# Value projection moved to PSUM slot 2 after the output stage, with VectorE placing it directly into `v_aug`

A Trainium2 kernel in raw Bass, reviewed for correctness before it was run.

## The reference

~~~python
import numpy as np
import jax
import jax.numpy as jnp
def _softmax(x, axis=-1):
    return jax.nn.softmax(x, axis=axis)
def _gelu(x):
    return jax.nn.gelu(x, approximate=True)
def _silu(x):
    return jax.nn.silu(x)
def _sigmoid(x):
    return jax.nn.sigmoid(x)
def _layernorm(x, axis=-1, eps=1e-05):
    m = jnp.mean(x, axis=axis, keepdims=True)
    v = jnp.var(x, axis=axis, keepdims=True)
    return (x - m) / jnp.sqrt(v + eps)
def _scatter_add(tgt, idx, src, axis=0):
    return tgt.at[idx].add(src)
def _segment_sum(src, seg, n):
    return jax.ops.segment_sum(src, seg, n)
kernel_name = 'mk_audio_tower_d1_tok_aud1d512_r4_2396b3'
def setup_inputs(seed: int=0):
    np.random.seed(seed)
    _w = jnp.asarray
    def _rec_inputs():
        import jax
        import jax.numpy as jnp
        _rk = jax.random.key(seed)
        x = -0.000928989 + 1.00043 * jax.random.normal(jax.random.fold_in(_rk, 1), (32, 2048), jnp.float32)
        return x
    x = _rec_inputs()
    def _L0_tok_setup():
        import jax, jax.numpy as jnp
        import numpy as np
        SEG_LEN = 48
        STRIDE = SEG_LEN // 2
        CURVATURE = 1.0
        BALL_EPS = 0.004
        MIN_NORM = 1e-15
        key = jax.random.key(seed)
        k1, k2, k3 = jax.random.split(key, 3)
        B, L, D = (128, 2048, 128)
        x_raw = jax.random.normal(k1, (B, L), dtype=jnp.float32)
        W = jax.random.normal(k2, (SEG_LEN, D), dtype=jnp.float32) * (1.0 / np.sqrt(SEG_LEN))
        b = jax.random.normal(k3, (D,), dtype=jnp.float32) * 0.01
        effective_scale = jnp.ones((1,), dtype=jnp.float32)
        return {'x_raw': x_raw, 'W': W, 'b': b, 'effective_scale': effective_scale}
    _L0_tok_all = _L0_tok_setup()
    _L0_tok_in = {k: v for k, v in _L0_tok_all.items() if k in ('W', 'b', 'effective_scale')}
    del _L0_tok_all
    def _L0_attn_setup():
        import jax, jax.numpy as jnp
        import numpy as np
        B, N, C = (4, 256, 128)
        HEADS, DIM_HEAD = (8, 64)
        DIM_E, DIM_S, DIM_H = (64, 64, 32)
        INNER = HEADS * DIM_HEAD
        def _sqdist(a, b):
            an = jnp.sum(a * a, -1)
            bn = jnp.sum(b * b, -1)
            return an[..., :, None] + bn[..., None, :] - 2.0 * jnp.einsum('bhnd,bhmd->bhnm', a, b)
        key = jax.random.key(seed)
        ks = jax.random.split(key, 10)
        s = 0.02
        return {'x': jax.random.normal(ks[0], (B, N, C), jnp.float32), 'w_qkv': jax.random.normal(ks[1], (3 * INNER, C), jnp.float32) * s, 'w_proj': jax.random.normal(ks[2], (C, INNER), jnp.float32) * s, 'b_proj': jnp.zeros((C,), jnp.float32), 'w_e': jax.random.normal(ks[3], (DIM_E, DIM_HEAD), jnp.float32) * s, 'b_e': jax.random.normal(ks[4], (DIM_E,), jnp.float32) * s, 'w_s': jax.random.normal(ks[5], (DIM_S, DIM_HEAD), jnp.float32) * s, 'b_s': jax.random.normal(ks[6], (DIM_S,), jnp.float32) * s, 'w_h': jax.random.normal(ks[7], (DIM_H, DIM_HEAD), jnp.float32) * s, 'b_h': jax.random.normal(ks[8], (DIM_H,), jnp.float32) * s, 'alpha': jnp.float32(1.0), 'beta': jnp.float32(1.0), 'gamma': jnp.float32(1.0), 'temperature': jnp.float32(1.0)}
    _L0_attn_all = _L0_attn_setup()
    _L0_attn_in = {k: v for k, v in _L0_attn_all.items() if k in ('w_qkv', 'w_proj', 'b_proj', 'w_e', 'b_e', 'w_s', 'b_s', 'w_h', 'b_h', 'alpha', 'beta', 'gamma', 'temperature')}
    del _L0_attn_all
    def _L0_ffn_setup():
        import jax, jax.numpy as jnp
        import numpy as np
        B, T, D = (4, 2048, 128)
        E, F, CAP = (8, 512, 1024)
        key = jax.random.key(seed)
        ks = jax.random.split(key, 6)
        s = 0.02
        return {'x': jax.random.normal(ks[0], (B, T, D), dtype=jnp.float32), 'Wr': jax.random.normal(ks[1], (D, E), dtype=jnp.float32) * s, 'W1': jax.random.normal(ks[2], (E, D, F), dtype=jnp.float32) * s, 'b1': jax.random.normal(ks[3], (E, F), dtype=jnp.float32) * s, 'W2': jax.random.normal(ks[4], (E, F, D), dtype=jnp.float32) * s, 'b2': jax.random.normal(ks[5], (E, D), dtype=jnp.float32) * s}
    _L0_ffn_all = _L0_ffn_setup()
    _L0_ffn_in = {k: v for k, v in _L0_ffn_all.items() if k in ('Wr', 'W1', 'b1', 'W2', 'b2')}
    del _L0_ffn_all
    return {'x': x, 'L0_tok_W': _L0_tok_in['W'], 'L0_tok_b': _L0_tok_in['b'], 'L0_tok_effective_scale': _L0_tok_in['effective_scale'], 'L0_attn_w_qkv': _L0_attn_in['w_qkv'], 'L0_attn_w_proj': _L0_attn_in['w_proj'], 'L0_attn_b_proj': _L0_attn_in['b_proj'], 'L0_attn_w_e': _L0_attn_in['w_e'], 'L0_attn_b_e': _L0_attn_in['b_e'], 'L0_attn_w_s': _L0_attn_in['w_s'], 'L0_attn_b_s': _L0_attn_in['b_s'], 'L0_attn_w_h': _L0_attn_in['w_h'], 'L0_attn_b_h': _L0_attn_in['b_h'], 'L0_attn_alpha': _L0_attn_in['alpha'], 'L0_attn_beta': _L0_attn_in['beta'], 'L0_attn_gamma': _L0_attn_in['gamma'], 'L0_attn_temperature': _L0_attn_in['temperature'], 'L0_ffn_Wr': _L0_ffn_in['Wr'], 'L0_ffn_W1': _L0_ffn_in['W1'], 'L0_ffn_b1': _L0_ffn_in['b1'], 'L0_ffn_W2': _L0_ffn_in['W2'], 'L0_ffn_b2': _L0_ffn_in['b2']}
def reference(x, L0_tok_W, L0_tok_b, L0_tok_effective_scale, L0_attn_w_qkv, L0_attn_w_proj, L0_attn_b_proj, L0_attn_w_e, L0_attn_b_e, L0_attn_w_s, L0_attn_b_s, L0_attn_w_h, L0_attn_b_h, L0_attn_alpha, L0_attn_beta, L0_attn_gamma, L0_attn_temperature, L0_ffn_Wr, L0_ffn_W1, L0_ffn_b1, L0_ffn_W2, L0_ffn_b2):
    import jax
    import jax.numpy as jnp
    def _L0_tok_ref(x_raw, W, b, effective_scale):
        import jax, jax.numpy as jnp
        import numpy as np
        SEG_LEN = 48
        STRIDE = SEG_LEN // 2
        CURVATURE = 1.0
        BALL_EPS = 0.004
        MIN_NORM = 1e-15
        B, L = x_raw.shape
        seg_len, D = W.shape
        N = (L - seg_len) // STRIDE + 1
        idx = jnp.arange(N)[:, None] * STRIDE + jnp.arange(seg_len)[None, :]
        segs = x_raw[:, idx]
        z = jnp.einsum('bnl,ld->bnd', segs, W) + b
        scale = jnp.tanh(effective_scale[0])
        u = z * scale
        sqrt_c = jnp.sqrt(jnp.float32(CURVATURE))
        u_norm = jnp.maximum(jnp.linalg.norm(u, axis=-1, keepdims=True), MIN_NORM)
        y = jnp.tanh(sqrt_c * u_norm) * u / (sqrt_c * u_norm)
        y_norm = jnp.maximum(jnp.linalg.norm(y, axis=-1, keepdims=True), MIN_NORM)
        maxnorm = (1.0 - BALL_EPS) / sqrt_c
        y = jnp.where(y_norm > maxnorm, y / y_norm * maxnorm, y)
        return y
    def _L0_attn_ref(x, w_qkv, w_proj, b_proj, w_e, b_e, w_s, b_s, w_h, b_h, alpha, beta, gamma, temperature):
        import jax, jax.numpy as jnp
        import numpy as np
        B, N, C = (4, 256, 128)
        HEADS, DIM_HEAD = (8, 64)
        DIM_E, DIM_S, DIM_H = (64, 64, 32)
        INNER = HEADS * DIM_HEAD
        def _sqdist(a, b):
            an = jnp.sum(a * a, -1)
            bn = jnp.sum(b * b, -1)
            return an[..., :, None] + bn[..., None, :] - 2.0 * jnp.einsum('bhnd,bhmd->bhnm', a, b)
        Bx, Nx, Cx = x.shape
        dh = w_e.shape[1]
        H = w_qkv.shape[0] // 3 // dh
        qkv = x @ w_qkv.T
        q, k, v = jnp.split(qkv, 3, axis=-1)
        to_heads = lambda t: t.reshape(Bx, Nx, H, dh).transpose(0, 2, 1, 3)
        q, k, v = (to_heads(q), to_heads(k), to_heads(v))
        eq, ek = (q @ w_e.T + b_e, k @ w_e.T + b_e)
        sq, sk = (q @ w_s.T + b_s, k @ w_s.T + b_s)
        sq = sq / jnp.maximum(jnp.linalg.norm(sq, axis=-1, keepdims=True), 1e-12)
        sk = sk / jnp.maximum(jnp.linalg.norm(sk, axis=-1, keepdims=True), 1e-12)
        hq, hk = (jnp.tanh(q @ w_h.T + b_h), jnp.tanh(k @ w_h.T + b_h))
        dE = jnp.sqrt(jnp.maximum(_sqdist(eq, ek), 1e-12))
        sim = jnp.einsum('bhnd,bhmd->bhnm', sq, sk)
        dS = jnp.arccos(jnp.clip(sim, -1.0 + 1e-06, 1.0 - 1e-06))
        un = jnp.sum(hq * hq, -1)
        vn = jnp.sum(hk * hk, -1)
        dns = jnp.maximum(_sqdist(hq, hk), 0.0)
        denom = (1.0 - un)[..., :, None] * (1.0 - vn)[..., None, :]
        arg = jnp.maximum(1.0 + 2.0 * dns / (denom + 1e-08), 1.0 + 1e-06)
        dH = jnp.arccosh(arg)
        sp = jax.nn.softplus
        D = sp(alpha) * dE + sp(beta) * dS + sp(gamma) * dH
        attn = jax.nn.softmax(-D / sp(temperature), axis=-1)
        out = jnp.einsum('bhnm,bhmd->bhnd', attn, v)
        out = out.transpose(0, 2, 1, 3).reshape(Bx, Nx, H * dh)
        return out @ w_proj.T + b_proj
    def _L0_ffn_ref(x, Wr, W1, b1, W2, b2):
        import jax, jax.numpy as jnp
        import numpy as np
        B, T, D = (4, 2048, 128)
        E, F, CAP = (8, 512, 1024)
        Bb, Tt, Dd = x.shape
        N = Bb * Tt
        C = min(CAP, N)
        x_flat = x.reshape(N, Dd)
        logits = x_flat @ Wr
        probs = jax.nn.softmax(logits, axis=0)
        vals, idx = jax.lax.top_k(probs.T, C)
        selected = x_flat[idx]
        h = jax.nn.gelu(jnp.einsum('ecd,edf->ecf', selected, W1) + b1[:, None, :], approximate=False)
        out_e = jnp.einsum('ecf,efd->ecd', h, W2) + b2[:, None, :]
        weighted = vals[..., None] * out_e
        output = jnp.zeros_like(x_flat).at[idx.reshape(-1)].add(weighted.reshape(-1, Dd))
        return output.reshape(Bb, Tt, Dd)
    h = _L0_tok_ref(x, L0_tok_W, L0_tok_b, L0_tok_effective_scale)
    h = h + _L0_attn_ref(_layernorm(h, axis=-1), L0_attn_w_qkv, L0_attn_w_proj, L0_attn_b_proj, L0_attn_w_e, L0_attn_b_e, L0_attn_w_s, L0_attn_b_s, L0_attn_w_h, L0_attn_b_h, L0_attn_alpha, L0_attn_beta, L0_attn_gamma, L0_attn_temperature)
    h = h + _L0_ffn_ref(_layernorm(h, axis=-1), L0_ffn_Wr, L0_ffn_W1, L0_ffn_b1, L0_ffn_W2, L0_ffn_b2)
    return h
_drawn_inputs = setup_inputs
def setup_inputs(seed=0):
    import zlib
    import numpy as np
    out = dict(_drawn_inputs(seed))
    spreads = {'L0_attn_b_proj': (0.0, 0.1)}
    factors = {'L0_tok_b': 5.509,
     'L0_attn_w_e': 8.0,
     'L0_attn_b_e': 64.0,
     'L0_attn_w_s': 18.783,
     'L0_attn_b_s': 64.0,
     'L0_attn_w_h': 6.771,
     'L0_attn_b_h': 8.0,
     'L0_ffn_Wr': 8.0,
     'L0_ffn_W1': 8.0,
     'L0_ffn_b1': 64.0,
     'L0_ffn_W2': 8.0,
     'L0_ffn_b2': 64.0}
    for name, (base, spread) in spreads.items():
        noise = np.random.default_rng([zlib.crc32(name.encode()), seed]).standard_normal(out[name].shape)
        drawn = base * np.exp(spread * noise) if base else spread * noise
        out[name] = jnp.asarray(drawn.astype(out[name].dtype))
    for name, factor in factors.items():
        out[name] = (out[name] * factor).astype(out[name].dtype)
    return out
~~~

## The kernel before

This version passed the check below.

Parts that the change does not touch are left out, as marked.

~~~python
from contextlib import ExitStack
from types import SimpleNamespace
import numpy as np
import concourse.bass as bass
from concourse import mybir
F32 = mybir.dt.float32
I32 = mybir.dt.int32
ALU = mybir.AluOpType
ACT = mybir.ActivationFunctionType
AX = mybir.AxisListType.X
P = 128
SEG, STRIDE = 48, 24
BALL_EPS, MIN_NORM = 0.004, 1e-15
HEADS, DH = 8, 64
DE, DS, DHY = 64, 64, 32
FEAT = DE + DS + DHY
LN_EPS = 1e-5
TINY = 2.0 ** -60
SIM_MAX = float(np.float32(1.0 - 1e-6))
ARG_MIN_HALF = float((np.float32(1.0 + 1e-6) - np.float32(1.0)) / 2)
NORM_SHIFT = 20
TOP = 1024
TB = 384
SET_SQRT, SET_LN_EXP, SET_ATAN_TANH = "sqrt_and_others", "natural_log_exp_and_others", "sigmoid_and_others"
def tower(nc, x, tok_W, tok_b, effective_scale, w_qkv, w_proj, b_proj, w_e, b_e, w_s, b_s, w_h, b_h,
          alpha, beta, gamma, temperature, Wr, W1, b1, W2, b2, out):
    B, L = x.shape
    D = tok_W.shape[1]
    N = (L - SEG) // STRIDE + 1
    T = B * N
    E, _, F = W1.shape
    NT = T // P
    NB = T // TB
    TPB = TB // P
    FC = F // P
    PAIRS = B // 2
    W2N = 2 * N
    INNER = HEADS * DH
    assert D == P and T == NT * P and T == NB * TB and B % 8 == 0 and P % E == 0
    h2_dram = nc.dram_tensor("h2_scratch", (T, D), F32, kind="Internal").ap()
    with ExitStack() as ctx:
        banks = [ctx.enter_context(nc.psum_tensor(f"slot{k}", [P, 2, 512], F32)) for k in range(4)]
        h2 = ctx.enter_context(nc.sbuf_tensor("h2", [P, NT, D], F32))
        ident = ctx.enter_context(nc.sbuf_tensor("ident", [P, P], F32))
        h2_saved = ctx.enter_context(nc.semaphore("h2_saved"))
        dims = SimpleNamespace(B=B, L=L, D=D, N=N, T=T, E=E, F=F, NT=NT, NB=NB, TPB=TPB, FC=FC,
                               PAIRS=PAIRS, W2N=W2N, INNER=INNER)
# ... lines 48 to 50 left out
def embed_and_attend(nc, dims, banks, ident, h2_dram, h2_saved, x, tok_W, tok_b, effective_scale,
                     w_qkv, w_proj, b_proj, w_e, b_e, w_s, b_s, w_h, b_h, alpha, beta, gamma, temperature):
    B, D, N, PAIRS, W2N, INNER = dims.B, dims.D, dims.N, dims.PAIRS, dims.W2N, dims.INNER
    L = dims.L
    QT = HEADS // 2
    HT = HEADS // 4
    CH = 4
    with ExitStack() as ctx:
        def sb(name, shape, dt=F32):
            return ctx.enter_context(nc.sbuf_tensor(name, shape, dt))
# ... lines 61 to 68 left out
        seg_w = sb("seg_w", [SEG + 1, D])
        w_heads = sb("w_heads", [DH, 2 * HEADS, D])
        w_es = sb("w_es", [DE + DS, DH])
        w_hy = sb("w_hy", [DHY, DH])
        w_v = sb("w_v", [P, 4, D])
        w_p = sb("w_p", [P, INNER])
        featT = sb("featT", [DH, FEAT])
        comp_e = sb("comp_e", [P, 2 * HEADS * DE])
        comp_s = sb("comp_s", [P, 2 * HEADS * DS])
        comp_h = sb("comp_h", [P, 2 * HEADS * DHY])
        w_vT = sb("w_vT", [P, INNER])
        w_pT = sb("w_pT", [P, 4, D])
        be2 = sb("be2", [P, 1])
# ... lines 82 to 97 left out
        xn = sb("xn", [N, 2, D])
        xT = sb("xT", [P, W2N])
        eq, eq_sq, ek_sq = (sb(n, [P, QT, W2N]) for n in ("eq", "eq_sq", "ek_sq"))
        ek_m2 = sb("ek_m2", [P, QT, 2, W2N])
        s_raw = sb("s_raw", [P, 2, QT, W2N])
        s_sq = sb("s_sq", [P, 2, QT, W2N])
        s_inv = sb("s_inv", [P, 2, QT, W2N])
        sq_n = sb("sq_n", [P, QT, W2N])
        sk_n = sb("sk_n", [P, QT, 2, W2N])
        hqk = sb("hqk", [P, 2, HT, W2N])
        hq_sq = sb("hq_sq", [P, HT, W2N])
        one_un = sb("one_un", [P, HT, W2N])
        hk_m2 = sb("hk_m2", [P, HT, 4, W2N])
        hk_sq4 = sb("hk_sq4", [P, HT, 4, W2N])
        hk_den = sb("hk_den", [P, HT, 4, W2N])
        v_new = sb("v_new", [N, 2, INNER])
        v_aug = sb("v_aug", [N, 2, HEADS, DH + 1])
        esb, csb, den, mq, rden, dist, su, sh, hs, hr, attnT = (
            sb(n, [N, 2, HEADS * N]) for n in ("esb", "csb", "den", "mq", "rden", "dist", "su", "sh", "hs",
                                               "hr", "attnT"))
        dmin = sb("dmin", [N, 2 * HEADS])
        rsum = sb("rsum", [N, 2, HEADS])
        o_tok = [sb(f"o_tok{k}", [N, HEADS, DH]) for k in range(2)]
        oT = [sb(f"oT{k}", [P, 4, N]) for k in range(2)]
        hres = sb("hres", [N, 2, D])
        h2_out = sb("h2_out", [N, 2, D])
        names = """ident_zero ident_ready consts_set picks_set seg_loaded seg_w_loaded weights_loaded
            params_loaded seg_turned segT_ready z_filled u_ready stats_ready ones_set stat_step stat_root softplus_step
            c_ready scale_ready
            w_turned featT_ready wvp_turned wvp_ready comp_filled comp_ready
            xn_ready xT_filled xT_ready eq_filled eq_ready eq_squared ek_filled ek_squared ek_ready
            sqf_filled sqf_ready skf_filled skf_ready s_squared snq_filled snk_filled s_norm_ready
            s_inv_step s_inv_ready sn_ready hf_filled hf_ready hq_squared un_filled un_ready hk_spread
            hk_squared hk_den_ready v_filled v_read v_placed e_filled e_read s_filled s_read
            hden_filled den_ready hdns_filled mq_ready rden_step rden_ready mq_scaled q_ready
            dist_rooted su_rooted sh_rooted hs_rooted hr_rooted w_step w_ready t_ready atan_ready g_ready
            log_ready dist_h dist_hs dmin_ready dist_shifted exp_ready attn_turned attnT_ready
            pv_filled rsum_ready o_ready o_turned oT_ready proj_filled hres_ready h2_ready
            """.split()
        s = SimpleNamespace(**{n: ctx.enter_context(nc.semaphore(n)) for n in names})
        seg_freed = [ctx.enter_context(nc.semaphore(f"seg_freed{k}")) for k in range(2)]
        seg_in = [ctx.enter_context(nc.semaphore(f"seg_in{k}")) for k in range(2)]
        block = ctx.enter_context(nc.Block())
        CHUNKS = B // CH
        COMP = [(g, min(3, 2 * HEADS - g)) for g in range(0, 2 * HEADS, 3)]
        COMP_AT = [(2, 0), (2, 1), (3, 0), (3, 1), (1, 1), (0, 0)]
        @block.sync
        def _(sp):
# ... lines 146 to 155 left out
            with sp.Fori(1, CHUNKS // 2) as i:
                for k in range(2):
                    sp.wait_ge(seg_freed[k], i)
                    load_seg(2 * i + k, k)
            sp.dma_start(w_heads[:], w_qkv[0:2 * INNER, :].rearrange("(g d) c -> d g c", d=DH)).then_inc(s.weights_loaded, 16)
            sp.dma_start(w_v[:], w_qkv[2 * INNER:3 * INNER, :].rearrange("(k p) c -> p k c", p=P)).then_inc(s.weights_loaded, 16)
            sp.dma_start(w_p[:], w_proj).then_inc(s.weights_loaded, 16)
            sp.dma_start(w_es[0:DE, :], w_e).then_inc(s.weights_loaded, 16)
# ... lines 164 to 175 left out
        WEIGHTS = 16 * 15
        PARAMS = 16 * 5
        @block.gpsimd
        def _(pool):
# ... lines 180 to 186 left out
            pool.memset(quarter[:], 0.25).then_inc(s.consts_set, 1)
            pool.memset(v_aug[:, :, :, DH:DH + 1], 1.0).then_inc(s.consts_set, 1)
            pool.memset(shift_bias[:], float(NORM_SHIFT * np.log(2.0) / 2)).then_inc(s.consts_set, 1)
            def features(nxt):
                pool.wait_ge(s.eq_ready, nxt + 1)
                pool.wait_ge(s.e_filled, 2 * nxt)
                pool.tensor_tensor(eq_sq[:], eq[:], eq[:], ALU.mult).then_inc(s.eq_squared, 1)
                pool.wait_ge(s.sqf_ready, nxt + 1)
                pool.wait_ge(s.snq_filled, nxt)
                pool.tensor_tensor(s_sq[:, 0], s_raw[:, 0], s_raw[:, 0], ALU.mult).then_inc(s.s_squared, 1)
                pool.wait_ge(s.skf_ready, nxt + 1)
                pool.wait_ge(s.snk_filled, nxt)
                pool.tensor_tensor(s_sq[:, 1], s_raw[:, 1], s_raw[:, 1], ALU.mult).then_inc(s.s_squared, 1)
            def hyperbolic_features(nxt):
                pool.wait_ge(s.hk_spread, 4 * nxt + 4)
                pool.wait_ge(s.hdns_filled, 2 * nxt)
                pool.wait_ge(s.hk_den_ready, HT * nxt)
                pool.tensor_tensor(hk_sq4[:], hk_m2[:], hk_m2[:], ALU.mult).then_inc(s.hk_squared, 1)
            def place_values(nxt):
                pool.wait_ge(s.v_read, nxt + 1)
                pool.wait_ge(s.pv_filled, 2 * nxt)
                pool.tensor_copy(v_aug[:, :, :, 0:DH].rearrange("n b h d -> n (b h) d"),
                                 v_new[:].rearrange("n b (h d) -> n (b h) d", d=DH)).then_inc(s.v_placed, 1)
            def scale_mq(nxt):
                pool.wait_ge(s.mq_ready, 2 * nxt + 2)
                pool.wait_ge(s.rden_ready, nxt + 1)
                pool.tensor_tensor(mq[:], mq[:], rden[:], ALU.mult).then_inc(s.mq_scaled, 1)
            def add_roots(cur):
                pool.wait_ge(s.hs_rooted, cur + 1)
                pool.wait_ge(s.hr_rooted, cur + 1)
                pool.tensor_tensor(hs[:], hs[:], hr[:], ALU.add).then_inc(s.g_ready, 1)
            def tangent(cur):
                pool.wait_ge(s.su_rooted, cur + 1)
                pool.wait_ge(s.w_ready, cur + 1)
                pool.tensor_tensor(su[:], su[:], sh[:], ALU.mult).then_inc(s.t_ready, 1)
            features(0)
            hyperbolic_features(0)
            place_values(0)
            scale_mq(0)
            with pool.Fori(0, PAIRS - 1) as p:
                add_roots(p)
                features(p + 1)
                tangent(p)
                hyperbolic_features(p + 1)
                place_values(p + 1)
                scale_mq(p + 1)
            add_roots(PAIRS - 1)
            tangent(PAIRS - 1)
        @block.tensor
        def _(pe):
            pe.wait_ge(s.ident_ready, 1)
            pe.wait_ge(s.seg_w_loaded, 32)
            with pe.Fori(0, CHUNKS // 2) as i:
                for k in range(2):
                    pe.wait_ge(seg_in[k], 16 * i + 16)
                    pe.wait_ge(s.segT_ready, 2 * i + k)
                    for j in range(CH):
                        last = pe.matmul(banks[k][0:SEG, 0, j * N:(j + 1) * N], seg[k][:, j, :], ident[0:N, 0:N],
                                         start=True, stop=True)
                    last.then_inc(seg_freed[k], 1)
                    pe.wait_ge(s.segT_ready, 2 * i + k + 1)
                    pe.wait_ge(s.u_ready, 2 * i + k)
                    for j in range(CH):
                        last = pe.matmul(banks[2 + k][0:N, 0, j * D:(j + 1) * D], segT[k][:, j * N:(j + 1) * N],
                                         seg_w[:], start=True, stop=True)
                    last.then_inc(s.z_filled, 1)
            pe.wait_ge(s.weights_loaded, WEIGHTS)
            pe.wait_ge(s.segT_ready, CHUNKS)
            pe.wait_ge(s.u_ready, CHUNKS)
            pe.transpose(banks[0][0:DH, 0, 0:P], w_es[:], ident[:])
            pe.transpose(banks[0][0:DH, 0, P:FEAT], w_hy[:], ident[0:DHY, 0:DHY]).then_inc(s.w_turned, 1)
            for k in range(4):
                pe.transpose(banks[0][:, 1, k * P:(k + 1) * P], w_v[:, k, :], ident[:])
# ... lines 260 to 263 left out
            for (g0, n), (sl, bk) in zip(COMP, COMP_AT):
                for j in range(n):
                    last = pe.matmul(banks[sl][:, bk, j * FEAT:(j + 1) * FEAT], w_heads[:, g0 + j, :], featT[:],
                                     start=True, stop=True)
                last.then_inc(s.comp_filled, 1)
            pe.wait_ge(s.comp_ready, len(COMP))
            pe.wait_ge(s.wvp_ready, 2)
            pe.wait_ge(s.picks_set, 16)
            def four(slot, comp, t0):
                for j in range(4):
                    last = pe.matmul(slot[:, j // 2, (j % 2) * W2N:(j % 2 + 1) * W2N],
                                     comp[:, (t0 + j) * P:(t0 + j + 1) * P], xT[:], start=True, stop=True)
                return last
            def features(nxt):
# ... lines 278 to 280 left out
                for j in range(2):
                    last = pe.transpose(sl[:, 0, j * N:(j + 1) * N], xn[:, j, :], ident[0:N, 0:N])
                last.then_inc(s.xT_filled, 1)
                pe.wait_ge(s.xT_ready, nxt + 1)
                pe.wait_ge(s.mq_ready, 2 * nxt)
                four(banks[1], comp_e, 0).then_inc(s.eq_filled, 1)
                four(banks[2], comp_e, QT).then_inc(s.ek_filled, 1)
                four(banks[3], comp_s, 0).then_inc(s.sqf_filled, 1)
                four(banks[0], comp_s, QT).then_inc(s.skf_filled, 1)
                pe.wait_ge(s.eq_ready, nxt + 1)
                for j in range(2):
                    last = pe.matmul(banks[1][0:N, j, 0:INNER], xT[:, j * N:(j + 1) * N], w_vT[:], start=True, stop=True)
                last.then_inc(s.v_filled, 1)
                pe.wait_ge(s.ek_ready, 2 * nxt + 2)
                pe.wait_ge(s.sqf_ready, nxt + 1)
                for side, signal in enumerate((s.snq_filled, s.snk_filled)):
                    pe.wait_ge(s.s_squared, 2 * nxt + side + 1)
                    for j in range(2):
                        last = pe.matmul(banks[2 + side][:, j, 0:2 * W2N], block64[:], s_sq[:, side, 2 * j:2 * j + 2, :],
                                         start=True, stop=True)
                    last.then_inc(signal, 1)
            def pair_out(sl, j, half):
                return sl[0:N, j, half * W2N:(half + 1) * W2N]
            def euclid_and_sphere(nxt):
                pe.wait_ge(s.eq_squared, nxt + 1)
                pe.wait_ge(s.ek_squared, nxt + 1)
                pe.wait_ge(s.skf_ready, nxt + 1)
                pe.wait_ge(s.v_read, nxt + 1)
                for b in range(2):
                    sl = banks[b]
                    tok = slice(b * N, (b + 1) * N)
                    for j in range(2):
                        for h in range(2):
                            o = sl[0:N, j, 0:4 * N].rearrange("p (t h m) -> p t h m", t=2, h=2)[:, :, h, :]
                            pe.matmul(o, pick2[:, h, :], ek_sq[:, 2 * j:2 * j + 2, tok], start=(h == 0),
                                      stop=False, skip_group_check=True)
                        for half in range(2):
                            t = 2 * j + half
                            pe.matmul(pair_out(sl, j, half), eq_sq[:, t, tok], pick2[:], start=False, stop=False,
                                      skip_group_check=True)
                            last = pe.matmul(pair_out(sl, j, half), eq[:, t, tok], ek_m2[:, t, :, tok],
                                             start=False, stop=(half == 1), skip_group_check=True)
                    last.then_inc(s.e_filled, 1)
                pe.wait_ge(s.sn_ready, 3 * nxt + 3)
                for b in range(2):
                    tok = slice(b * N, (b + 1) * N)
                    for t in range(QT):
                        last = pe.matmul(pair_out(banks[2 + b], t // 2, t % 2), sq_n[:, t, tok], sk_n[:, t, :, tok],
                                         start=True, stop=True)
                    last.then_inc(s.s_filled, 1)
            def hyperbolic_features(nxt):
                pe.wait_ge(s.e_read, 2 * nxt + 1)
                for side in range(2):
                    for j in range(HT):
                        t = side * HT + j
                        last = pe.matmul(banks[0][:, side, j * W2N:(j + 1) * W2N], comp_h[:, t * P:(t + 1) * P], xT[:],
                                         start=True, stop=True)
                last.then_inc(s.hf_filled, 1)
                pe.wait_ge(s.hq_squared, nxt + 1)
                pe.wait_ge(s.e_read, 2 * nxt + 2)
                pe.matmul(banks[1][:, 0, 0:HT * W2N], block32[:], hq_sq[:], start=True, stop=True).then_inc(s.un_filled, 1)
            def hyperbolic_scores(nxt):
                pe.wait_ge(s.un_ready, nxt + 1)
                pe.wait_ge(s.hk_den_ready, HT * nxt + HT)
                pe.wait_ge(s.s_read, 2 * nxt + 2)
                pe.wait_ge(s.h2_ready, 2 * nxt)
                for b in range(2):
                    tok = slice(b * N, (b + 1) * N)
                    for t in range(HT):
                        last = pe.matmul(banks[2 * b][0:N, t, 0:4 * N], one_un[:, t, tok], hk_den[:, t, :, tok],
                                         start=True, stop=True)
                    last.then_inc(s.hden_filled, 1)
                    for t in range(HT):
                        o = banks[2 * b + 1][0:N, t, 0:4 * N]
                        pe.matmul(o, quarter[:], hk_sq4[:, t, :, tok], start=True, stop=False)
                        pe.matmul(o, hq_sq[:, t, tok], pick4[:], start=False, stop=False)
                        last = pe.matmul(o, hqk[:, 0, t, tok], hk_m2[:, t, :, tok], start=False, stop=True)
                    last.then_inc(s.hdns_filled, 1)
            def output(cur, last_pair=False):
# ... lines 360 to 362 left out
                else:
                    pe.wait_ge(s.s_read, 2 * cur + 4)
                    pe.wait_ge(s.hf_ready, cur + 2)
                    pe.wait_ge(s.un_ready, cur + 2)
                pe.wait_ge(s.exp_ready, cur + 1)
                pe.wait_ge(s.v_placed, cur + 1)
                for b, (kt, kp, kq) in enumerate(((2, 3, 0), (1, 2, 3))):
                    for h in range(HEADS):
# ... lines 371 to 374 left out
                    for h in range(HEADS):
                        last = pe.matmul(banks[kp][0:N, h // 4, (h % 4) * (DH + 1):(h % 4 + 1) * (DH + 1)],
                                         attnT[:, b, h * N:(h + 1) * N], v_aug[:, b, h, :], start=True, stop=True)
                    last.then_inc(s.pv_filled, 1)
                    pe.wait_ge(s.o_ready, 4 * cur + 2 * b + 2)
                    for k in range(4):
                        last = pe.transpose(banks[kq][:, 0, k * N:(k + 1) * N],
                                            o_tok[b][:, 2 * k:2 * k + 2, :].rearrange("p h d -> p (h d)"), ident[0:N, 0:N])
                    last.then_inc(s.o_turned, 1)
                    pe.wait_ge(s.oT_ready, 2 * cur + b + 1)
                    for k in range(4):
                        last = pe.matmul(banks[kq][0:N, 1, 0:D], oT[b][:, k, :], w_pT[:, k, :], start=(k == 0), stop=(k == 3))
                    last.then_inc(s.proj_filled, 1)
            features(0)
            euclid_and_sphere(0)
            hyperbolic_features(0)
            hyperbolic_scores(0)
            with pe.Fori(0, PAIRS - 1) as p:
                features(p + 1)
                euclid_and_sphere(p + 1)
                hyperbolic_features(p + 1)
                output(p)
                hyperbolic_scores(p + 1)
            output(PAIRS - 1, last_pair=True)
        @block.scalar
        def _(act):
            act.wait_ge(s.params_loaded, PARAMS)
            act.activation(scale_t[:], raw5[:, 4:5], ACT.Tanh).then_inc(s.scale_ready, 1)
            act.activation(sp_abs[:], raw5[:, 0:4], ACT.Abs).then_inc(s.softplus_step, 1)
            act.wait_ge(s.softplus_step, 1)
            act.preload_act_table_set(SET_LN_EXP)
            act.activation(sp_abs[:], sp_abs[:], ACT.Exp, scale=-1.0).then_inc(s.softplus_step, 1)
# ... lines 407 to 418 left out
            act.wait_ge(s.w_turned, 1)
            act.copy(featT[:], banks[0][0:DH, 0, 0:FEAT]).then_inc(s.featT_ready, 1)
            act.wait_ge(s.wvp_turned, 1)
            act.copy(w_vT[:], banks[0][:, 1, :]).then_inc(s.wvp_ready, 1)
            act.copy(w_pT[:].rearrange("p k c -> p (k c)"), banks[1][:, 0, :]).then_inc(s.wvp_ready, 1)
            for n, ((g0, m), (sl, bk)) in enumerate(zip(COMP, COMP_AT)):
# ... lines 425 to 440 left out
            def feature_evacuation(nxt):
# ... lines 442 to 444 left out
                act.wait_ge(s.eq_filled, nxt + 1)
                act.wait_ge(s.e_filled, 2 * nxt)
                act.wait_ge(s.eq_squared, nxt)
                act.activation(tiles(eq[:]), pe_out[1], ACT.Identity, bias=be2[:]).then_inc(s.eq_ready, 1)
                act.wait_ge(s.ek_filled, nxt + 1)
                act.activation(tiles(ek_sq[:]), pe_out[2], ACT.Square, bias=be2[:]).then_inc(s.ek_squared, 1)
# ... lines 451 to 474 left out
            def roots(cur):
                act.wait_ge(s.e_read, 2 * cur + 2)
                act.wait_ge(s.attn_turned, 2 * cur)
                act.activation(flat(dist[:]), flat(esb[:]), ACT.Sqrt, scale=c_e2[0:N, :]).then_inc(s.dist_rooted, 1)
                act.wait_ge(s.s_read, 2 * cur + 2)
                act.wait_ge(s.dist_hs, cur)
                act.activation(flat(su[:]), flat(csb[:]), ACT.Sqrt, scale=-0.5, bias=0.5).then_inc(s.su_rooted, 1)
# ... lines 482 to 533 left out
        def _(dve):
# ... lines 535 to 598 left out
            def normalise(nxt):
                dve.wait_ge(s.xT_filled, nxt)
                for j in range(2):
                    b = 2 * nxt + j
                    dve.tensor_scalar(xn[:, j, :], u[:, bass.ds(b, 1), :].rearrange("n b d -> n (b d)"), st["gain"][:, bass.ds(b, 1)],
                                      st["shift"][:, bass.ds(b, 1)], ALU.mult, ALU.add).then_inc(s.xn_ready, 1)
                dve.wait_ge(s.xT_filled, nxt + 1)
                dve.wait_ge(s.hf_filled, nxt)
                dve.wait_ge(s.v_filled, nxt)
                dve.tensor_copy(xT[:], banks[0][:, 0, 0:W2N]).then_inc(s.xT_ready, 1)
            def key_and_value_evacuation(nxt):
                dve.wait_ge(s.ek_squared, nxt + 1)
                dve.wait_ge(s.e_filled, 2 * nxt)
                for h in range(2):
                    r = slice(64 * h, 64 * h + 64)
                    dve.tensor_scalar(ek_m2[r, :, h, :].rearrange("p (j t) w -> p j t w", j=2),
                                      banks[2][r, :, 0:2 * W2N].rearrange("p j (t w) -> p j t w", t=2),
                                      be2[r, :], -2.0, ALU.add, ALU.mult).then_inc(s.ek_ready, 1)
                dve.wait_ge(s.v_filled, nxt + 1)
                dve.wait_ge(s.v_placed, nxt)
                dve.tensor_copy(v_new[:], banks[1][0:N, :, :]).then_inc(s.v_read, 1)
            def guarded_norms(nxt):
                dve.wait_ge(s.sn_ready, 3 * nxt)
                for side, k, signal in ((0, 2, s.snq_filled), (1, 3, s.snk_filled)):
                    dve.wait_ge(signal, nxt + 1)
                    dve.tensor_scalar(tiles(s_inv[:, side]), banks[k][:, :, 0:2 * W2N], 1e-24,
                                      2.0 ** NORM_SHIFT, ALU.max, ALU.mult).then_inc(s.s_norm_ready, 1)
            def unit_features(nxt):
                dve.wait_ge(s.s_inv_ready, nxt + 1)
                dve.wait_ge(s.s_filled, 2 * nxt)
                dve.tensor_tensor(sq_n[:], s_raw[:, 0], s_inv[:, 0], ALU.mult).then_inc(s.sn_ready, 1)
                for h in range(2):
                    r = slice(64 * h, 64 * h + 64)
                    dve.tensor_tensor(sk_n[r, :, h, :], s_raw[r, 1], s_inv[r, 1], ALU.mult).then_inc(s.sn_ready, 1)
            def scores_to_sbuf(nxt):
                dve.wait_ge(s.dist_rooted, nxt)
                for b in range(2):
                    dve.wait_ge(s.e_filled, 2 * nxt + b + 1)
                    dve.tensor_scalar(esb[:, b, :].rearrange("p (j w) -> p j w", j=2), banks[b][0:N, :, 0:4 * N],
                                      1e-12, None, ALU.max).then_inc(s.e_read, 1)
                dve.wait_ge(s.sh_rooted, nxt)
                for b in range(2):
                    dve.wait_ge(s.s_filled, 2 * nxt + b + 1)
                    dve.tensor_scalar(csb[:, b, :].rearrange("p (j w) -> p j w", j=2), banks[2 + b][0:N, :, 0:4 * N],
                                      -SIM_MAX, SIM_MAX, ALU.max, ALU.min).then_inc(s.s_read, 1)
            def hyperbolic_features(nxt):
                dve.wait_ge(s.hf_ready, nxt + 1)
                dve.wait_ge(s.hdns_filled, 2 * nxt)
                dve.wait_ge(s.hk_squared, nxt)
                for h in range(4):
                    r = slice(32 * h, 32 * h + 32)
                    dve.tensor_scalar(hk_m2[r, :, h, :], hqk[r, 1], -2.0, None, ALU.mult).then_inc(s.hk_spread, 1)
                dve.wait_ge(s.un_filled, nxt + 1)
                dve.tensor_scalar(flat(one_un[:]), banks[1][:, 0, 0:HT * W2N], -1.0, 1.0, ALU.mult, ALU.add)\
                   .then_inc(s.un_ready, 1)
                dve.wait_ge(s.hk_squared, nxt + 1)
                for t in range(HT):
                    dve.scalar_tensor_tensor(flat(hk_den[:, t]), flat(hk_sq4[:, t]), -0.25, flat(pick4_32nd[:]),
                                             ALU.mult, ALU.add).then_inc(s.hk_den_ready, 1)
            def hyperbolic_scores(nxt):
                for b in range(2):
# ... lines 660 to 662 left out
                        dve.wait_ge(s.hr_rooted, nxt)
                    dve.tensor_scalar(den[:, b, :].rearrange("p (j w) -> p j w", j=2), banks[2 * b][0:N, :, 0:4 * N],
                                      1e-8, TINY, ALU.add, ALU.max).then_inc(s.den_ready, 1)
                    dve.wait_ge(s.hdns_filled, 2 * nxt + b + 1)
                    dve.wait_ge(s.den_ready, 2 * nxt + b + 1)
                    dve.scalar_tensor_tensor(mq[:, b, :].rearrange("p (j w) -> p j w", j=2),
                                             den[:, b, :].rearrange("p (j w) -> p j w", j=2), TINY,
                                             banks[2 * b + 1][0:N, :, 0:4 * N], ALU.is_gt, ALU.mult)\
                       .then_inc(s.mq_ready, 1)
            def clamp_q(cur):
                dve.wait_ge(s.mq_scaled, cur + 1)
                dve.tensor_scalar(flat(mq[:]), flat(mq[:]), ARG_MIN_HALF, None, ALU.max).then_inc(s.q_ready, 1)
            def add_hyperbolic(cur):
                dve.wait_ge(s.dist_rooted, cur + 1)
                dve.wait_ge(s.log_ready, cur + 1)
                dve.scalar_tensor_tensor(flat(dist[:]), flat(hs[:]), c_h[0:N, :], flat(dist[:]), ALU.mult,
                                         ALU.add).then_inc(s.dist_h, 1)
            def add_spherical(cur):
                dve.wait_ge(s.dist_h, cur + 1)
# ... lines 682 to 691 left out
            def output(cur):
                for b, (kp, kq) in enumerate(((3, 0), (2, 3))):
                    n = 2 * cur + b
                    dve.wait_ge(s.pv_filled, n + 1)
                    pv = banks[kp][0:N, :, 0:4 * (DH + 1)].rearrange("p j (h d) -> p j h d", h=4)
                    dve.reciprocal(rsum[:, b, :].rearrange("p (j h) -> p j h", j=2), pv[:, :, :, DH]).then_inc(s.rsum_ready, 1)
                    dve.wait_ge(s.rsum_ready, n + 1)
                    dve.wait_ge(s.o_turned, 2 * cur)
                    for j in range(2):
                        dve.tensor_tensor(o_tok[b][:, 4 * j:4 * j + 4, :], pv[:, j, :, 0:DH],
                                          rsum[:, b, 4 * j:4 * j + 4].unsqueeze(2).broadcast_to([N, 4, DH]),
                                          ALU.mult).then_inc(s.o_ready, 1)
                    dve.wait_ge(s.o_turned, n + 1)
                    dve.wait_ge(s.proj_filled, 2 * cur)
                    dve.tensor_copy(flat(oT[b][:]), banks[kq][:, 0, 0:4 * N]).then_inc(s.oT_ready, 1)
                    if b == 0:
                        dve.wait_ge(h2_saved, 16 * cur)
                    dve.scalar_tensor_tensor(hres[:, b, :], u[:, bass.ds(n, 1), :].rearrange("p a d -> p (a d)"),
                                             st["f"][:, bass.ds(n, 1)], bproj[0:N, :], ALU.mult, ALU.add)\
                       .then_inc(s.hres_ready, 1)
                    dve.wait_ge(s.hres_ready, n + 1)
                    dve.wait_ge(s.proj_filled, n + 1)
                    dve.tensor_tensor(h2_out[:, b, :], banks[kq][0:N, 1, 0:D], hres[:, b, :], ALU.add)\
                       .then_inc(s.h2_ready, 1)
            normalise(0)
            key_and_value_evacuation(0)
            guarded_norms(0)
            unit_features(0)
            scores_to_sbuf(0)
            hyperbolic_features(0)
            hyperbolic_scores(0)
            with dve.Fori(0, PAIRS - 1) as p:
                clamp_q(p)
                normalise(p + 1)
                key_and_value_evacuation(p + 1)
                guarded_norms(p + 1)
                add_hyperbolic(p)
                unit_features(p + 1)
                add_spherical(p)
                scores_to_sbuf(p + 1)
                hyperbolic_features(p + 1)
                output(p)
                hyperbolic_scores(p + 1)
            clamp_q(PAIRS - 1)
            add_hyperbolic(PAIRS - 1)
            add_spherical(PAIRS - 1)
            output(PAIRS - 1)
def experts(nc, dims, banks, ident, h2, h2_dram, h2_saved, Wr, W1, b1, W2, b2, out):
    D, T, E, F, NT, NB, TPB, FC, PAIRS = (dims.D, dims.T, dims.E, dims.F, dims.NT, dims.NB, dims.TPB, dims.FC,
                                          dims.PAIRS)
    REPS = P // E
    AHEAD = 2
    SHIFTS = [26, 22, 18, 14, 10, 6, 2, 0]
    ROUNDS = len(SHIFTS)
    THIRD = NT // 3
    with ExitStack() as ctx:
        def sb(name, shape, dt=F32):
            return ctx.enter_context(nc.sbuf_tensor(name, shape, dt))
# ... lines 750 to 788 left out
        s = SimpleNamespace(**{n: ctx.enter_context(nc.semaphore(n + "2")) for n in names})
        w_in = [ctx.enter_context(nc.semaphore(f"experts_in{k}")) for k in range(2)]
# ... lines 791 to 823 left out
        def _(pe):
# ... lines 825 to 831 left out
            for n in range(NB):
                pe.wait_ge(s.x2T_ready, (NT + 3) // 4)
                pe.matmul(seven[n][:, 0:TB], wr_reps[:].rearrange("p r e -> p (r e)"), x2T[:, n * TB:(n + 1) * TB],
                          start=True, stop=True).then_inc(s.logits_filled, 1)
            def ffn_block(n, e_blocks, w1e, w2e):
                for c in range(FC):
                    pe.matmul(hid_bank[c], w1e[:, c * P:(c + 1) * P], x2T[:, bass.ds(n * TB, TB)], start=True,
                              stop=True).then_inc(s.hid_filled, 1)
                for c in range(FC):
                    pe.wait_ge(s.hid_ready, FC * e_blocks + c + 1)
                    for t in range(TPB):
                        last = pe.matmul(y_bank[:, t * D:(t + 1) * D], hid[c][:, t * P:(t + 1) * P], w2e[:, c, :],
                                         start=(c == 0 and t == 0), stop=(c == FC - 1), skip_group_check=True)
                last.then_inc(s.y_filled, 1)
            pe.wait_ge(s.exp_ready, NB)
            pe.wait_ge(s.b1T_ready, 1)
            for e in range(AHEAD):
                pe.wait_ge(w_in[e], 32)
                with pe.Fori(0, NB) as n:
                    if e == 0:
                        pe.wait_ge(s.y_kept, n)
                        ffn_block(n, n, w1[e], w2[e])
                        pe.wait_ge(s.enough_ready, n + 1)
                        pe.matmul(count_bank[:, 0:1], same[:], enough[:], start=True, stop=True).then_inc(s.digits_filled, 1)
                    else:
                        pe.wait_ge(s.y_kept, NB * e + n)
                        ffn_block(n, NB * e + n, w1[e], w2[e])
                if e == 0:
                    for r in range(NB, ROUNDS):
                        pe.wait_ge(s.enough_ready, r + 1)
                        pe.matmul(count_bank[:, 0:1], same[:], enough[:], start=True, stop=True).then_inc(s.digits_filled, 1)
            pe.wait_ge(s.gates_ready, 1)
            for t in range(NT):
# ... lines 865 to 868 left out
            for g in range((NT + 3) // 4):
                if g >= 2:
                    pe.wait_ge(s.acc_ready, g - 1)
                for t in range(4 * g, min(4 * g + 4, NT)):
                    last = pe.matmul(free[g % 2][:, (t % 4) * D:(t % 4 + 1) * D], above[0:E, t * P:(t + 1) * P], b2_sb[:],
                                     start=True, stop=True)
                last.then_inc(s.bias_filled, 1)
            with pe.Fori(AHEAD // 2, E // 2) as i:
# ... lines 877 to 1028 left out
_INS = ['x', 'L0_tok_W', 'L0_tok_b', 'L0_tok_effective_scale', 'L0_attn_w_qkv', 'L0_attn_w_proj', 'L0_attn_b_proj',
# ... lines 1030 to 1032 left out
_OUTS = [((32, 84, 128), 'float32')]
def kernel(**inputs):
# ... lines 1035 to 1040 left out
    for name in _INS:
# ... lines 1042 to 1045 left out
        args.append(nc.dram_tensor(f"in_{name}_dram", a.shape, _mybir.dt.from_np(a.dtype), kind="ExternalInput").ap())
    for i, (shape, dtype) in enumerate(_OUTS):
        dt = _mybir.dt.from_np(_np.dtype(dtype))
        args.append(nc.dram_tensor(f"out_{i}_dram", shape, dt, kind="ExternalOutput").ap())
# ... lines 1050 to 1054 left out
~~~

## The change

The value path drops its staging tile `v_new` and the GpSimd copy. TensorE now computes the value projection in a separate `values` step that fills `banks[2]` after the previous pair's output, and VectorE copies it from PSUM straight into `v_aug`. This removes one SBUF tile, one semaphore and one GpSimd pass per pair. It also frees `banks[1]` early, so the Euclidean scores need to wait only for the `eq` evacuation.

~~~diff
--- before.py
+++ after.py
@@ -109,9 +109,8 @@
         one_un = sb("one_un", [P, HT, W2N])
         hk_m2 = sb("hk_m2", [P, HT, 4, W2N])
         hk_sq4 = sb("hk_sq4", [P, HT, 4, W2N])
         hk_den = sb("hk_den", [P, HT, 4, W2N])
-        v_new = sb("v_new", [N, 2, INNER])
         v_aug = sb("v_aug", [N, 2, HEADS, DH + 1])
         esb, csb, den, mq, rden, dist, su, sh, hs, hr, attnT = (
             sb(n, [N, 2, HEADS * N]) for n in ("esb", "csb", "den", "mq", "rden", "dist", "su", "sh", "hs",
                                                "hr", "attnT"))
@@ -127,9 +126,9 @@
             w_turned featT_ready wvp_turned wvp_ready comp_filled comp_ready
             xn_ready xT_filled xT_ready eq_filled eq_ready eq_squared ek_filled ek_squared ek_ready
             sqf_filled sqf_ready skf_filled skf_ready s_squared snq_filled snk_filled s_norm_ready
             s_inv_step s_inv_ready sn_ready hf_filled hf_ready hq_squared un_filled un_ready hk_spread
-            hk_squared hk_den_ready v_filled v_read v_placed e_filled e_read s_filled s_read
+            hk_squared hk_den_ready v_filled v_placed e_filled e_read s_filled s_read
             hden_filled den_ready hdns_filled mq_ready rden_step rden_ready mq_scaled q_ready
             dist_rooted su_rooted sh_rooted hs_rooted hr_rooted w_step w_ready t_ready atan_ready g_ready
             log_ready dist_h dist_hs dmin_ready dist_shifted exp_ready attn_turned attnT_ready
             pv_filled rsum_ready o_ready o_turned oT_ready proj_filled hres_ready h2_ready
@@ -201,13 +200,8 @@
                 pool.wait_ge(s.hk_spread, 4 * nxt + 4)
                 pool.wait_ge(s.hdns_filled, 2 * nxt)
                 pool.wait_ge(s.hk_den_ready, HT * nxt)
                 pool.tensor_tensor(hk_sq4[:], hk_m2[:], hk_m2[:], ALU.mult).then_inc(s.hk_squared, 1)
-            def place_values(nxt):
-                pool.wait_ge(s.v_read, nxt + 1)
-                pool.wait_ge(s.pv_filled, 2 * nxt)
-                pool.tensor_copy(v_aug[:, :, :, 0:DH].rearrange("n b h d -> n (b h) d"),
-                                 v_new[:].rearrange("n b (h d) -> n (b h) d", d=DH)).then_inc(s.v_placed, 1)
             def scale_mq(nxt):
                 pool.wait_ge(s.mq_ready, 2 * nxt + 2)
                 pool.wait_ge(s.rden_ready, nxt + 1)
                 pool.tensor_tensor(mq[:], mq[:], rden[:], ALU.mult).then_inc(s.mq_scaled, 1)
@@ -220,16 +214,14 @@
                 pool.wait_ge(s.w_ready, cur + 1)
                 pool.tensor_tensor(su[:], su[:], sh[:], ALU.mult).then_inc(s.t_ready, 1)
             features(0)
             hyperbolic_features(0)
-            place_values(0)
             scale_mq(0)
             with pool.Fori(0, PAIRS - 1) as p:
                 add_roots(p)
                 features(p + 1)
                 tangent(p)
                 hyperbolic_features(p + 1)
-                place_values(p + 1)
                 scale_mq(p + 1)
             add_roots(PAIRS - 1)
             tangent(PAIRS - 1)
         @block.tensor
@@ -286,27 +278,28 @@
                 four(banks[1], comp_e, 0).then_inc(s.eq_filled, 1)
                 four(banks[2], comp_e, QT).then_inc(s.ek_filled, 1)
                 four(banks[3], comp_s, 0).then_inc(s.sqf_filled, 1)
                 four(banks[0], comp_s, QT).then_inc(s.skf_filled, 1)
-                pe.wait_ge(s.eq_ready, nxt + 1)
-                for j in range(2):
-                    last = pe.matmul(banks[1][0:N, j, 0:INNER], xT[:, j * N:(j + 1) * N], w_vT[:], start=True, stop=True)
-                last.then_inc(s.v_filled, 1)
                 pe.wait_ge(s.ek_ready, 2 * nxt + 2)
                 pe.wait_ge(s.sqf_ready, nxt + 1)
                 for side, signal in enumerate((s.snq_filled, s.snk_filled)):
                     pe.wait_ge(s.s_squared, 2 * nxt + side + 1)
                     for j in range(2):
                         last = pe.matmul(banks[2 + side][:, j, 0:2 * W2N], block64[:], s_sq[:, side, 2 * j:2 * j + 2, :],
                                          start=True, stop=True)
                     last.then_inc(signal, 1)
+            def values(nxt):
+                pe.wait_ge(s.o_ready, 4 * nxt)
+                for j in range(2):
+                    last = pe.matmul(banks[2][0:N, j, 0:INNER], xT[:, j * N:(j + 1) * N], w_vT[:], start=True, stop=True)
+                last.then_inc(s.v_filled, 1)
             def pair_out(sl, j, half):
                 return sl[0:N, j, half * W2N:(half + 1) * W2N]
             def euclid_and_sphere(nxt):
                 pe.wait_ge(s.eq_squared, nxt + 1)
                 pe.wait_ge(s.ek_squared, nxt + 1)
                 pe.wait_ge(s.skf_ready, nxt + 1)
-                pe.wait_ge(s.v_read, nxt + 1)
+                pe.wait_ge(s.eq_ready, nxt + 1)
                 for b in range(2):
                     sl = banks[b]
                     tok = slice(b * N, (b + 1) * N)
                     for j in range(2):
@@ -342,8 +335,9 @@
             def hyperbolic_scores(nxt):
                 pe.wait_ge(s.un_ready, nxt + 1)
                 pe.wait_ge(s.hk_den_ready, HT * nxt + HT)
                 pe.wait_ge(s.s_read, 2 * nxt + 2)
+                pe.wait_ge(s.v_placed, nxt + 1)
                 pe.wait_ge(s.h2_ready, 2 * nxt)
                 for b in range(2):
                     tok = slice(b * N, (b + 1) * N)
                     for t in range(HT):
@@ -387,14 +381,16 @@
                     last.then_inc(s.proj_filled, 1)
             features(0)
             euclid_and_sphere(0)
             hyperbolic_features(0)
+            values(0)
             hyperbolic_scores(0)
             with pe.Fori(0, PAIRS - 1) as p:
                 features(p + 1)
                 euclid_and_sphere(p + 1)
                 hyperbolic_features(p + 1)
                 output(p)
+                values(p + 1)
                 hyperbolic_scores(p + 1)
             output(PAIRS - 1, last_pair=True)
         @block.scalar
         def _(act):
@@ -605,19 +601,16 @@
                 dve.wait_ge(s.xT_filled, nxt + 1)
                 dve.wait_ge(s.hf_filled, nxt)
                 dve.wait_ge(s.v_filled, nxt)
                 dve.tensor_copy(xT[:], banks[0][:, 0, 0:W2N]).then_inc(s.xT_ready, 1)
-            def key_and_value_evacuation(nxt):
+            def key_evacuation(nxt):
                 dve.wait_ge(s.ek_squared, nxt + 1)
                 dve.wait_ge(s.e_filled, 2 * nxt)
                 for h in range(2):
                     r = slice(64 * h, 64 * h + 64)
                     dve.tensor_scalar(ek_m2[r, :, h, :].rearrange("p (j t) w -> p j t w", j=2),
                                       banks[2][r, :, 0:2 * W2N].rearrange("p j (t w) -> p j t w", t=2),
                                       be2[r, :], -2.0, ALU.add, ALU.mult).then_inc(s.ek_ready, 1)
-                dve.wait_ge(s.v_filled, nxt + 1)
-                dve.wait_ge(s.v_placed, nxt)
-                dve.tensor_copy(v_new[:], banks[1][0:N, :, :]).then_inc(s.v_read, 1)
             def guarded_norms(nxt):
                 dve.wait_ge(s.sn_ready, 3 * nxt)
                 for side, k, signal in ((0, 2, s.snq_filled), (1, 3, s.snk_filled)):
                     dve.wait_ge(signal, nxt + 1)
@@ -668,8 +661,13 @@
                     dve.scalar_tensor_tensor(mq[:, b, :].rearrange("p (j w) -> p j w", j=2),
                                              den[:, b, :].rearrange("p (j w) -> p j w", j=2), TINY,
                                              banks[2 * b + 1][0:N, :, 0:4 * N], ALU.is_gt, ALU.mult)\
                        .then_inc(s.mq_ready, 1)
+            def place_values(nxt):
+                dve.wait_ge(s.v_filled, nxt + 1)
+                dve.wait_ge(s.pv_filled, 2 * nxt)
+                dve.tensor_copy(v_aug[:, :, :, 0:DH], banks[2][0:N, :, :].rearrange("n b (h d) -> n b h d", d=DH))\
+                   .then_inc(s.v_placed, 1)
             def clamp_q(cur):
                 dve.wait_ge(s.mq_scaled, cur + 1)
                 dve.tensor_scalar(flat(mq[:]), flat(mq[:]), ARG_MIN_HALF, None, ALU.max).then_inc(s.q_ready, 1)
             def add_hyperbolic(cur):
@@ -713,25 +711,27 @@
                     dve.wait_ge(s.proj_filled, n + 1)
                     dve.tensor_tensor(h2_out[:, b, :], banks[kq][0:N, 1, 0:D], hres[:, b, :], ALU.add)\
                        .then_inc(s.h2_ready, 1)
             normalise(0)
-            key_and_value_evacuation(0)
+            key_evacuation(0)
             guarded_norms(0)
             unit_features(0)
             scores_to_sbuf(0)
             hyperbolic_features(0)
+            place_values(0)
             hyperbolic_scores(0)
             with dve.Fori(0, PAIRS - 1) as p:
                 clamp_q(p)
                 normalise(p + 1)
-                key_and_value_evacuation(p + 1)
+                key_evacuation(p + 1)
                 guarded_norms(p + 1)
                 add_hyperbolic(p)
                 unit_features(p + 1)
                 add_spherical(p)
                 scores_to_sbuf(p + 1)
                 hyperbolic_features(p + 1)
                 output(p)
+                place_values(p + 1)
                 hyperbolic_scores(p + 1)
             clamp_q(PAIRS - 1)
             add_hyperbolic(PAIRS - 1)
             add_spherical(PAIRS - 1)
~~~

## The check

The check is the build for the chip, then a run in the instruction-level simulator with its race detector on. The run must end, and the outputs must be finite and agree with the reference within bounds. The ways it can end:

A. it passes
B. a data race: two accesses to the same memory (SBUF, PSUM or DRAM) that nothing orders, a PSUM bank conflict among them
C. a semaphore race: a wait that different increments can meet, or an increment or clear that is not ordered with a wait and can change what the wait sees
D. deadlock or hang: instructions wait on each other for ever, whether the build finds the cycle, the simulator stops, or the run times out
E. NaN or inf turns up in an output or on the way
F. wrong values: finite, but they differ from the reference by more than the check allows
G. a read of memory that was never written or still holds another tile's data, or an access out of bounds
H. the build refuses the kernel: no space, an operand or instruction that the hardware rules do not allow, or a check of the builder such as low-precision accumulation
I. the chip stops the program with an error

## The review, before the run

**`banks[2]`, the place that deserves the least trust.** Within one pair this slot holds, in order:
- the ek features and the snq norms;
- the spherical scores of b=0 (`banks[2 + b]`);
- the previous pair's attention transposes (kt=2) and its PV for b=1 (kp=2);
- now the values;
- finally hden for b=1.

The only guard on the new write is `pe.wait_ge(s.o_ready, 4 * nxt)`.

*Trips nxt ≥ 1.* `output(cur)` runs first on TensorE and waits `s.s_read, 2 * cur + 4`, which equals 2·nxt+2, so both score reads are over. VectorE adds four to `o_ready` per pair, and its last two are the b=1 reads of PV in slot 2. The wait for 4·nxt therefore covers the PV, and these trips are safe.

*Trip 0.* `values(0)` follows `hyperbolic_features(0)` with no `output` in between, and `o_ready >= 0` holds at once. What TensorE has waited for by then:
- `sn_ready` 3, before it filled the scores;
- `e_read` 1;
- `hq_squared` 1;
- `e_read` 2.

VectorE's `scores_to_sbuf(0)` issues e b=0, e b=1, s b=0, s b=1. The second `e_read` increment comes from the instruction just before the read of `banks[2][0:N, :, 0:4 * N]` into `csb`, so it does not cover that read.

`hq_squared` does not appear in the VectorE or GpSimd loop code, so it must come from ScalarE's omitted code. It squares tanh features that depend on `hf_filled`, which TensorE issues after `e_read` 1. That chain has no reason to include `s_read`. The visible ScalarE wait on `s_read` is in `roots(cur)`, which needs the completed scores.

The wait `s.s_read, 2 * nxt + 2` stands in `hyperbolic_scores(0)`, after `values(0)` has already been issued. Nothing therefore orders VectorE's read of the b=0 scores before TensorE's write. Both touch rows 0–83 and columns 0–335 of both banks of the slot. The old code put V in `banks[1]` after `eq_ready`, so it had no such hazard.

Favourable timing may let the read finish first, because ScalarE's tanh and square delay TensorE. A detector that follows ordering still sees an unordered pair. The Trainium skill's page "PSUM — Partial Sum Buffer" says the hardware does not arbitrate such accesses.

**Slot 2 after the values.** `hyperbolic_scores` now waits `s.v_placed, nxt + 1` before hden. The next ek fill waits `mq_ready` 2·nxt, which VectorE reaches after `place_values`. Safe.

**`banks[1]`.** The Euclidean scores replaced the `v_read` wait with `eq_ready, nxt + 1`, which covers ScalarE's read of the slot. Safe.

**`xT`.** `values` reads it late, but `normalise` still waits `s.v_filled, nxt` before rewriting it. Safe.

**`v_aug`.** VectorE waits `pv_filled, 2 * nxt` before overwriting, and TensorE waits `v_placed, cur + 1` before PV. The ones column is disjoint from the copy. GpSimd's memset precedes its `eq_squared` increment, which TensorE waits for. Safe.

**Deadlock.** VectorE runs `output(p)`, `place_values(p+1)`, `hyperbolic_scores(p+1)`. TensorE runs the matching order with `values(p+1)` between. `o_ready` reaches 4(p+1) inside VectorE's `output(p)`. No cycle.

**Semaphores.** `v_filled` and `v_placed` each gain one per pair from one engine. Every visible `v_read` use is removed.

**Shapes and build.** The copy is [84, 2, 8, 64] on both sides in fp32, with one PSUM input. Each value matmul has 512 columns, exactly one bank, and `start=True`. SBUF use falls.

**Numerics.** The same product is copied in fp32. Values would change only if the unordered write landed early.

Chances: A 8%, B 85%, C 1%, D 2%, E 0.5%, F 2%, G 0.5%, H 1%, I 0%.

Forecast: B.

## The result

The version failed with a data race.

~~~text
PsumBankConflict: PSUM bank conflict (core 0): PE WRITE(slot2) and the earlier DVE READ(slot2) both use PSUM bank 4, partitions 0-31, and nothing orders them: the earlier instruction is DVE instruction #91 and engine PE is only synchronized with DVE instructions through #90. Two engines may not access one 2048-byte PSUM bank within the same 32-partition quadrant at the same time, reads included and whether or not their bytes overlap (here partitions 0-83 on DVE and 0-83 on PE): the bank is one single-ported RAM per partition and the hardware does not arbitrate. On trn2 the NEFF runs to completion and NRT reports TRAINIUM_NC_ERROR_TYPE_PSUM_COLLISION (NRT_EXEC_COMPLETED_WITH_ERR, code 1004), a colliding read can return corrupted data and a colliding Activation or DVE write is mostly dropped; measured for every pairing of a PE write, an Activation read or write and a DVE read or write in one block, clean across quadrants and across banks. Order the two with a semaphore wait, or put them on different banks. (neuron-cc's scheduler fences such pairs, in a pass concourse does not run; Tile serializes the accesses to each PSUM bank.)
Prior Instruction I-1030 : DVE TensorScalarPtr wait:S[s_filled]>=1 out=[dt.float32@csb_set:[[1344, 84], [1, 672]]] in=[dt.float32@slot2_set:[[1024, 84], [512, 2], [1, 336]], -0.9999989867210388, 0.9999989867210388] op0=AluOpType.max reverse0=False op1=AluOpType.min reverse1=False apply_transpose=False is_tensor_scalar_addr=False is_scalar_tensor_tensor=False is_tensor_tensor_scan=False negate_second_output=False  update:S[s_read]++1
Current Instruction I-353 :  PE Matmult wait:S[o_ready]>=0 out=[dt.float32@slot2_set:[[1024, 84], [1, 512]]] in=[dt.float32@w_vT_set:[[512, 128], [1, 512]], dt.float32@xT_set:[[168, 128], [1, 84]]] start_tensor_calc=True stop_tensor_calc=True tile_size=(128, 128) tile_position=(0, 0) 
~~~

## The repair

A later version passed the same check. Against the failing version:

~~~diff
--- before.py
+++ after.py
@@ -282,18 +282,19 @@
                 pe.wait_ge(s.ek_ready, 2 * nxt + 2)
                 pe.wait_ge(s.sqf_ready, nxt + 1)
                 for side, signal in enumerate((s.snq_filled, s.snk_filled)):
                     pe.wait_ge(s.s_squared, 2 * nxt + side + 1)
                     for j in range(2):
                         last = pe.matmul(banks[2 + side][:, j, 0:2 * W2N], block64[:], s_sq[:, side, 2 * j:2 * j + 2, :],
                                          start=True, stop=True)
                     last.then_inc(signal, 1)
             def values(nxt):
+                pe.wait_ge(s.s_read, 2 * nxt + 1)
                 pe.wait_ge(s.o_ready, 4 * nxt)
                 for j in range(2):
                     last = pe.matmul(banks[2][0:N, j, 0:INNER], xT[:, j * N:(j + 1) * N], w_vT[:], start=True, stop=True)
                 last.then_inc(s.v_filled, 1)
             def pair_out(sl, j, half):
                 return sl[0:N, j, half * W2N:(half + 1) * W2N]
             def euclid_and_sphere(nxt):
                 pe.wait_ge(s.eq_squared, nxt + 1)
                 pe.wait_ge(s.ek_squared, nxt + 1)
~~~

## Why

**The fault.** The change moved the value projection from `banks[1]` to `banks[2]` and gave it one guard of its own, `pe.wait_ge(s.o_ready, 4 * nxt)`. That wait protects slot 2 against VectorE's PV reads of the previous pair. It does not name VectorE's read of the same pair's b=0 spherical scores in slot 2, which `scores_to_sbuf` copies from `banks[2 + b][0:N, :, 0:4 * N]` into `csb` with `.then_inc(s.s_read, 1)`.

**Trip 0 by count.** TensorE runs `euclid_and_sphere(0)`, `hyperbolic_features(0)`, `values(0)`, with no `output` between. The guard is `o_ready >= 0`, which orders nothing. The tool prints exactly this: `wait:S[o_ready]>=0`.

In `scores_to_sbuf(0)` VectorE issues four copies:
- esb b=0 and esb b=1, which raise `e_read` to 1 and 2;
- csb b=0, from slot 2, which raises `s_read` to 1;
- csb b=1, from slot 3, which raises `s_read` to 2.

The last VectorE increment that TensorE waits for before `values(0)` is `pe.wait_ge(s.e_read, 2 * nxt + 2)`, that is 2. It comes from the second copy.

The message names the prior instruction by `wait:S[s_filled]>=1` and its output in `csb`, so it is the csb copy for b=0 of pair 0. It is VectorE #91, and TensorE is synchronized "through #90", which by the count above is the copy just before it. TensorE also waits for `hq_squared`. The line that increments it is left out, but the message shows that this chain reaches no VectorE instruction past #90.

The write is the first value matmul (j=0, bank 4). The read spans banks 4 and 5, 336 columns in each, partitions 0-83, so the bank and the quadrants coincide. The bytes overlap too.

The matching wait, `pe.wait_ge(s.s_read, 2 * nxt + 2)`, stands in `hyperbolic_scores`, one step after the values are issued. Before the change it came before every TensorE write to slot 2 that follows the scores on trip 0.

**Later trips.** `output(cur)` waits `s.s_read, 2 * cur + 4` before it uses the slots. With cur = nxt - 1 this is 2·nxt + 2, so the same pair is already ordered there. Only the peeled first trip is open.

**The repair.** It is one line in `values`: `pe.wait_ge(s.s_read, 2 * nxt + 1)`. `s_read` gains two per pair, from VectorE alone and in order, so 2·nxt + 1 means that the b=0 copy of pair nxt has completed. The b=1 copy reads slot 3 and need not be awaited here. On trip 0 the wait is for 1, the increment of #91 itself. On later trips it is already met.

This is a cure. It orders the read before the write through the increment on the reading instruction. It adds no cycle, because VectorE reaches that copy without needing the values. Nothing else in the failing version was altered, and the result passed, so the other moved waits (`v_placed`, `eq_ready`, `v_filled`) held as written.

**Not settled.** The checker stopped on missing order. No run shows whether the matmul would have landed before, during or after the read, or whether `csb` would have been wrong. Moving the existing `s_read` wait from `hyperbolic_scores` into `values` should also work; not run.

## On a chip

Yes, if the two accesses overlap in time: the Trainium skill's page "PSUM — Partial Sum Buffer" says a TensorE write and a VectorE read on one bank and quadrant are not arbitrated, raise a collision error (status 1004) and mostly give the reader wrong data. Even without a collision, a value matmul that lands before the copy would replace the b=0 scores, as the code shows. How often the timing would bring this about is not shown.

## The review in hindsight

The review named the cause and chose the right letter. The deciding step was to list the tenants of `banks[2]` within one pair and then test the guard separately for trip 0: "`values(0)` follows `hyperbolic_features(0)` with no `output` in between, and `o_ready >= 0` holds at once."

It then counted the VectorE copies and found that "The second `e_read` increment comes from the instruction just before the read", which is the tool's #90 against #91.

One link rested on code left out, that the `hq_squared` chain "has no reason to include `s_read`". It was an inference from the visible lines, and the message bears it out. The places it called safe agree with the repaired version, which passed with those lines unchanged.

## What to carry to other kernels

When a PSUM write is moved to another slot, list every read of that slot, and every write to it by another engine, in the same pair and in the previous one, and find a wait for each that stands before the new write in the writer's own program order. Evaluate the guard at trip 0 with numbers: a wait for 4·0 orders nothing, and a peeled first trip lacks the waits that the loop body inherits from the stage in front. A wait that sits one step later in the same stream, or an increment from the instruction just before the read, does not cover the read.
